# A change to a kernel

A Trainium2 kernel in Tile for eight cores. Each change is traced through the code before it is run; then its result is given, and at the end why.

## The inputs

From the reference program:

~~~python
kernel_name = 'mk_seq_postln_d1_jaxref_r8_c85992'
~~~

The reference program's inputs, by name, type and shape, before any split over the cores:

~~~text
L0_attn_h: bfloat16 [4, 1024, 128]
L0_attn_ln_w: bfloat16 [2, 128]
L0_attn_ln_b: bfloat16 [2, 128]
L0_attn_Wk: bfloat16 [2, 128, 128]
L0_attn_Wv: bfloat16 [2, 128, 128]
L0_attn_Wr: bfloat16 [2, 128, 128]
L0_attn_Wo: bfloat16 [2, 128, 128]
L0_ffn_router_w: bfloat16 [128, 8]
L0_ffn_router_b: bfloat16 [8]
L0_ffn_w_c_fc: bfloat16 [8, 128, 512]
L0_ffn_b_c_fc: bfloat16 [8, 1, 512]
L0_ffn_w_gate: bfloat16 [8, 128, 512]
L0_ffn_b_gate: bfloat16 [8, 1, 512]
L0_ffn_w_c_proj: bfloat16 [8, 512, 128]
L0_ffn_b_c_proj: bfloat16 [8, 1, 128]
~~~

## The kernel

This version passes the check below.

~~~python
import numpy as np
import concourse.bass as bass
import concourse.tile as tile
from concourse import mybir
from concourse.replica_groups import get_cc_xor_peer_info
F32 = mybir.dt.float32
F16 = mybir.dt.float16
BF16 = mybir.dt.bfloat16
ALU = mybir.AluOpType
ACTF = mybir.ActivationFunctionType
AX = mybir.AxisListType
ENG = mybir.EngineType
NE = 4
CAP = 307
CP = 308
SP_ = 384
D = 128
CH = 256
NCH = 2
NT = 8
def input_shard_spec():
    batch = ("core_a", "core_b")
    return {
        "L0_attn_h": (batch, "hbm", None),
        "L0_ffn_w_c_fc": ("hbm", None, None),
        "L0_ffn_b_c_fc": ("hbm", None, None),
        "L0_ffn_w_gate": ("hbm", None, None),
        "L0_ffn_b_gate": ("hbm", None, None),
        "L0_ffn_w_c_proj": ("hbm", None, None),
        "L0_ffn_b_c_proj": ("hbm", None, None),
    }
class Env:
    pass
class Ordered:
    def __init__(self, tc, eng):
        self.tc, self.eng = tc, eng
    def __getattr__(self, name):
        f = getattr(self.eng, name)
        return lambda *a, **k: self.tc.keep_in_program_order(f(*a, **k))
def kernel(tc, ins, outs):
    nc = tc.nc
    g = Env()
    g.out = outs[0]
    with (
        tc.sbuf_pool(name="const", bufs=1) as cp,
        tc.sbuf_pool(name="work", bufs=3) as wp,
        tc.tile_pool(name="dram", bufs=1, space=bass.MemoryType.DRAM) as dp,
    ):
        g.cp, g.wp, g.dp = cp, wp, dp
        _load(tc, nc, ins, g)
        with tc.collective(replica_groups=[list(range(8))], shared_outs=g.shared, sems=8) as cc:
            with tc.psum_pool(name="ps1", bufs=1) as pp:
                _mix(tc, nc, cc, g, pp)
            with tc.psum_pool(name="ps2", bufs=1, reuse_waits="tile") as pp:
                _moe(tc, nc, cc, g, pp)
def _load(tc, nc, ins, g):
    cp = g.cp
    nc.scalar.preload_act_table_set("natural_log_exp_and_others")
    hb = g.hb = cp.tile([128, NCH, 2, D], BF16, name="hb")
    hsrc = ins["L0_attn_h"][0].rearrange("(c p j) d -> p c j d", c=NCH, p=128)
    nc.sync.dma_start(out=hb[:, 0], in_=hsrc[:, 0])
    nc.scalar.dma_start(out=hb[:, 1], in_=hsrc[:, 1])
    w_raw = g.w_raw = cp.tile([128, 4, 2, D], BF16, name="w_raw")
    def wload(eng, k, nm):
        eng.dma_start(out=w_raw[:, k], in_=ins[nm].rearrange("l e d -> e l d"))
    fvec = g.fvec = cp.tile([32, D], BF16, name="fvec")
    lnw = g.lnw = cp.tile([128, 2, D], BF16, name="lnw")
    lnb = g.lnb = cp.tile([128, 2, D], BF16, name="lnb")
    idx = g.idx = cp.tile([128, 2 * CH], F32, name="idx")
    nc.gpsimd.memset(lnb[:], 0.0)
    one2 = g.one2 = cp.tile([128, 128], BF16, name="one2")
    nc.gpsimd.memset(one2[:], 1.0)
    nc.gpsimd.iota(idx[:], pattern=[[1, 2 * CH]], base=1, channel_multiplier=0, allow_small_or_imprecise_dtypes=True)
    nc.sync.dma_start(out=lnw[:].rearrange("p l d -> p (l d)"), in_=ins["L0_attn_ln_w"][:, :].flatten().partition_broadcast(128))
    wload(nc.scalar, 1, "L0_attn_Wv")
    wload(nc.sync, 0, "L0_attn_Wk")
    wload(nc.scalar, 2, "L0_attn_Wr")
    nc.sync.dma_start(out=lnb[0:1].rearrange("p l d -> p (l d)"), in_=ins["L0_attn_ln_b"][:, :].flatten().unsqueeze(0))
    wload(nc.sync, 3, "L0_attn_Wo")
    nc.sync.dma_start(out=fvec[0:16], in_=ins["L0_ffn_b_c_fc"].rearrange("e o (t p) -> (e o t) p", p=128))
    nc.sync.dma_start(out=fvec[16:32], in_=ins["L0_ffn_b_gate"].rearrange("e o (t p) -> (e o t) p", p=128))
    rw = cp.tile([128, 8], BF16, name="rw")
    rb = g.rb = cp.tile([128, 8], BF16, name="rb")
    nc.sync.dma_start(out=rw[:], in_=ins["L0_ffn_router_w"][:, :])
    nc.sync.dma_start(out=rb[:], in_=ins["L0_ffn_router_b"][:].partition_broadcast(128))
    pid_s = nc.sync.partition_id()
    h4 = (pid_s % 2) * 4
    g.hs = (1 - pid_s % 2, pid_s % 2)
    rwl = g.rwl = cp.tile([128, 2, NE], BF16, name="rwl")
    rbl = g.rbl = cp.tile([128, 2, NE], BF16, name="rbl")
    wfc = g.wfc = cp.tile([128, NE, 512], BF16, name="wfc")
    wga = g.wga = cp.tile([128, NE, 512], BF16, name="wga")
    wpr = g.wpr = cp.tile([128, NE, 4, D], BF16, name="wpr")
    nc.sync.dma_start(out=wga[:], in_=ins["L0_ffn_w_gate"].rearrange("e c h -> c e h"))
    nc.sync.dma_start(out=wfc[:], in_=ins["L0_ffn_w_c_fc"].rearrange("e c h -> c e h"))
    for k, o4 in enumerate((h4, 4 - h4)):
        nc.sync.dma_start(out=rwl[:, k], in_=ins["L0_ffn_router_w"][:, bass.ds(o4, 4)])
        nc.sync.dma_start(out=rbl[:, k], in_=ins["L0_ffn_router_b"][bass.ds(o4, 4)].partition_broadcast(128))
    bpr = g.bpr = cp.tile([128, D], BF16, name="bpr")
    gT = g.gT = cp.tile([128, 2, 512], BF16, name="gT")
    pin = g.pin = tc.keep_in_program_order
    g.carry = [cp.tile([128, 1], F32, name="carry%d" % l) for l in range(2)]
    for l in range(2):
        nc.gpsimd.memset(g.carry[l][:], 0.0)
    identf = g.identf = cp.tile([128, 128], F32, name="identf")
    nc.gpsimd.memset(identf[:], 0.0)
    nc.gpsimd.affine_select(out=identf[:], in_=identf[:], compare_op=ALU.not_equal, fill=1.0, base=0,
                            pattern=[[-1, 128]], channel_multiplier=1)
    identb = g.identb = cp.tile([128, 128], BF16, name="identb")
    nc.gpsimd.memset(identb[:], 0.0)
    nc.gpsimd.affine_select(out=identb[:], in_=identb[:], compare_op=ALU.not_equal, fill=1.0, base=0,
                            pattern=[[-1, 128]], channel_multiplier=1)
    zf = g.zf = cp.tile([128, 512], BF16, name="zf")
    g.zf_ins = g.pin(nc.vector.memset(zf[:], 0.0))
    eps = g.eps = cp.tile([128, 1], F32, name="eps")
    pin(nc.vector.memset(eps[:], 1e-5))
    decay = g.decay = cp.tile([128, CH], F32, name="decay")
    for k in range(2):
        pin(nc.vector.memset(decay[:, k * D:(k + 1) * D], 0.95))
    g.hv4 = (nc.vector.partition_id() % 2) * 4
    identh = g.identh = cp.tile([128, 128], F16, name="identh")
    nc.gpsimd.tensor_copy(identh[:], identf[:])
    nc.gpsimd.memset(bpr[:], 0.0)
    lows = g.lows = cp.tile([128, 128], BF16, name="lows")
    nc.gpsimd.memset(lows[:], 0.0)
    g.lgp = cp.tile([128, NT, 8], F32, name="lgp")
    g.x1a = cp.tile([128, NT, D], BF16, name="x1a")
    g.recv1 = [cp.tile([128, 2 * D], BF16, name="recv1_%d" % c) for c in range(2)]
    g.recv2 = [cp.tile([128, 8, 2 * D], BF16, name="recv2_%d" % c) for c in range(2)]
    g.shared = [g.carry[0][:], g.carry[1][:], g.lgp[:], g.x1a[:], g.recv1[0][:], g.recv1[1][:], g.recv2[0][:], g.recv2[1][:]]
    g.wpr_load = lambda: nc.sync.dma_start(out=wpr[:], in_=ins["L0_ffn_w_c_proj"].rearrange("e (t p) c -> p e t c", p=128))
    nc.sync.dma_start(out=bpr[4:8], in_=ins["L0_ffn_b_c_proj"].rearrange("e o c -> (e o) c"))
    g.rw = rw
def _late_consts(tc, nc, g):
    cp, lows = g.cp, g.lows
    P = Ordered(tc, nc.gpsimd)
    P.affine_select(out=lows[:], in_=lows[:], compare_op=ALU.is_gt, fill=-1.0, base=0, pattern=[[1, 128]],
                    channel_multiplier=-1)
    iot = g.iot = cp.tile([128, CP], F16, name="iot")
    P.iota(iot[:], pattern=[[1, CP]], base=0, channel_multiplier=0, allow_small_or_imprecise_dtypes=True)
    sidx = g.sidx = cp.tile([128, 5], F32, name="sidx")
    P.iota(sidx[:, 0:3], pattern=[[128, 3]], base=0, channel_multiplier=1, allow_small_or_imprecise_dtypes=True)
    P.iota(sidx[:, 3:5], pattern=[[128, 2]], base=64, channel_multiplier=1, allow_small_or_imprecise_dtypes=True)
    P.iota(sidx[64:128, 2:3], pattern=[[0, 1]], base=0, channel_multiplier=1, allow_small_or_imprecise_dtypes=True)
    P.affine_select(out=sidx[0:64, 2:3], in_=sidx[0:64, 2:3], compare_op=ALU.is_gt, fill=-7.0, base=CAP - 256,
                    pattern=[[0, 1]], channel_multiplier=-1)
    P.affine_select(out=sidx[:, 4:5], in_=sidx[:, 4:5], compare_op=ALU.is_gt, fill=-7.0, base=CAP - 192,
                    pattern=[[0, 1]], channel_multiplier=-1)
    rmask = g.rmask = cp.tile([128, NE, 2 * NT], BF16, name="rmask")
    P.memset(rmask[:], 1.0)
    P.memset(rmask[:, :, 0:1], 0.0)
    g.a = []
    for e in range(NE):
        a = cp.tile([128, 4, SP_], BF16, name="a%d" % e)
        if e % 2:
            P.memset(a[:, :, 0:64], 0.0)
            P.memset(a[:, :, 64 + CAP:SP_], 0.0)
        else:
            P.memset(a[:, :, CAP:SP_], 0.0)
        g.a.append(a)
def _gate_consts(tc, nc, g):
    cp, P = g.cp, Ordered(tc, nc.gpsimd)
    low = -1e30
    msk = cp.tile([128, 2, 2, 5, 8], F32, name="msk")
    P.memset(msk[:, 0], low)
    P.memset(msk[:, 1], 0.0)
    for v, x in ((0, 0.0), (1, low)):
        for pr in range(2):
            P.memset(msk[:, v, pr, 0:2, 2 * pr:2 * pr + 1], x)
            P.memset(msk[:, v, pr, 3:5, 2 * pr + 1:2 * pr + 2], x)
            P.memset(msk[0:64, v, pr, 2, 2 * pr:2 * pr + 1], x)
            P.memset(msk[64:128, v, pr, 2, 2 * pr + 1:2 * pr + 2], x)
    gc = g.gc = cp.tile([128, 2, 2, 5, 8], F32, name="gc")
    rb = g.rbl[:].rearrange("p k e -> p (k e)").unsqueeze(1).to_broadcast([128, 20, 8])
    P.tensor_tensor(gc[:].rearrange("p v q t e -> p (v q t) e"), msk[:].rearrange("p v q t e -> p (v q t) e"), rb, ALU.add)
def _slot_consts(tc, nc, g):
    cp, P = g.cp, Ordered(tc, nc.gpsimd)
    P.memset(g.gT[:], 0.0)
    xd = g.xd = cp.tile([128, NE, SP_], BF16, name="xd")
    for e in range(NE):
        if e % 2:
            P.memset(xd[:, e, 0:64], 0.0)
            P.memset(xd[:, e, 64 + CAP:SP_], 0.0)
        else:
            P.memset(xd[:, e, CAP:SP_], 0.0)
class _Stats:
    def __init__(self, tc, nc, wp, g, n):
        self.tc, self.nc, self.g = tc, nc, g
        self.st = wp.tile([128, n, 6], F32, name="st")
        self.mv = wp.tile([128, n, 2], F32, name="mv")
        self.ve = wp.tile([128, n], F32, name="ve")
        self.rs = wp.tile([128, n], F32, name="rs")
        self.pin = tc.keep_in_program_order
    def bn(self, i, src):
        return self.pin(self.nc.vector.bn_stats(self.st[:, i], src))
    def aggr(self, i, n=1):
        for k in range(i, i + n):
            x = self.pin(self.nc.vector.bn_aggr(self.mv[:, k], self.st[:, k]))
        return x
    def root(self, i, n):
        act = self.nc.scalar.activation
        self.pin(act(self.ve[:, i:i + n], self.mv[:, i:i + n, 1], ACTF.Ln, bias=self.g.eps[:, 0:1]))
        return self.pin(act(self.rs[:, i:i + n], self.ve[:, i:i + n], ACTF.Exp, scale=-0.5))
    def root_act(self, i, n):
        return self.pin(self.nc.scalar.activation(self.ve[:, i:i + n], self.mv[:, i:i + n, 1], ACTF.Sqrt, bias=self.g.eps[:, 0:1]))
    def recip(self, i, n):
        self.pin(self.nc.vector.reciprocal(self.rs[:, i:i + n], self.ve[:, i:i + n]))
def _neg_mean(nc, wp, pin, mv, rs):
    n = rs.shape[1]
    nm = wp.tile([128, n], F32, name="nm")
    pin(nc.vector.scalar_tensor_tensor(nm[:], mv[:, :, 0], -1.0, rs[:], ALU.mult, ALU.mult))
    return nm
def _mix(tc, nc, cc, g, pp):
    cp, wp = g.cp, g.wp
    hb, identf, identb, decay = g.hb, g.identf, g.identb, g.decay
    def psT(name, shape=(128, 512), dt=F32):
        return pp.tile(list(shape), dt, name=name, tag="T", bufs=3)
    def psK(name, shape=(128, 512), dt=F32):
        return pp.tile(list(shape), dt, name=name, tag="K", bufs=2)
    def psW(name, shape=(128, 512), dt=F32):
        return pp.tile(list(shape), dt, name=name, tag="W", bufs=2)
    pin = g.pin
    F = pp.tile([128, 512], F32, name="F", tag="F", bufs=1)
    dk = cp.tile([128, 2 * CH], F32, name="dk")
    pin(nc.scalar.activation(dk[:], g.idx[:], ACTF.Copy, scale=-float(np.log(0.95))))
    def fill(after, n):
        for _ in range(n):
            m = nc.tensor.matmul(F[:], lhsT=g.zf[:, 0:128], rhs=g.zf[:], start=True, stop=True)
            tc.add_manual_dep(m.ins, after.ins.name, mybir.DependencyInfo(mybir.DependencyClass.Sync,
                                                                         mybir.DependencyReason.DATA), reason="fill")
            pin(m)
    g.fill = fill
    fill(g.zf_ins, 7)
    x1f = g.x1f = cp.tile([128, 4, D], F32, name="x1f")
    W = [psW("W%d" % c) for c in range(NCH)]
    Wx = [w[:, 0:272].rearrange("p (j d) -> p j d", j=2) for w in W]
    Wv, zv = [w[:, :, 0:D] for w in Wx], [w[:, :, D:136] for w in Wx]
    V, A, mm, tr = nc.vector, nc.scalar, nc.tensor.matmul, nc.tensor.transpose
    wT = cp.tile([128, 3, 2, D], BF16, name="wT")
    woT = cp.tile([128, 2, 136], F32, name="woT")
    wo32 = cp.tile([128, 2, D], F32, name="wo32")
    neg = cp.tile([128, 128], BF16, name="neg")
    rwc = cp.tile([128, 8], F32, name="rwc")
    rw2 = cp.tile([128, 2, 8], F16, name="rw2")
    hT = cp.tile([128, 4, D], BF16, name="hT")
    pin(A.activation(neg[:], g.one2[:], ACTF.Copy, scale=-1.0 / D))
    pw = psT("pw", (128, 1024), BF16)
    pwv = pw[:, 0:768].rearrange("p (k l d) -> p k l d", k=3, l=2)
    def wtr(ks):
        for k in ks:
            for l in range(2):
                pin(tr(pwv[:, k, l], g.w_raw[:, k, l], identb[:]))
    wtr((1, 0))
    def normed(l):
        src = [hb[:, c] if l == 0 else Wv[c] for c in range(NCH)]
        t = _Stats(tc, nc, wp, g, 4)
        xc = wp.tile([128, NCH, 2, D], F32, name="xc")
        xn = wp.tile([128, NCH, 2, D], F32, name="xn")
        pt = [psT("pt"), psT("pt")]
        def center(i):
            c, j = divmod(i, 2)
            pin(V.scalar_tensor_tensor(xc[:, c, j], src[c][:, j], t.mv[:, i, 0:1], g.lnw[:, l], ALU.subtract, ALU.mult))
        def scaled(i):
            c, j = divmod(i, 2)
            if i < 2:
                pin(A.activation(xn[:, c, j], xc[:, c, j], ACTF.Copy, scale=t.rs[:, i:i + 1]))
            else:
                pin(V.tensor_scalar(xn[:, c, j], xc[:, c, j], t.rs[:, i:i + 1], None, ALU.mult))
        t.bn(0, src[0][:, 0])
        k = t.bn(1, src[0][:, 1])
        if l:
            fill(k, 3)
        t.aggr(0, 2)
        t.root(0, 2)
        t.bn(2, src[1][:, 0])
        center(0)
        k = t.bn(3, src[1][:, 1])
        if l:
            fill(k, 2)
        center(1)
        t.aggr(2, 2)
        scaled(0)
        scaled(1)
        t.root(2, 2)
        center(2)
        center(3)
        scaled(2)
        scaled(3)
        if l == 0:
            _late_consts(tc, nc, g)
        else:
            _gate_consts(tc, nc, g)
        for c in range(NCH):
            ptv = pt[c][:, 0:CH].rearrange("d (p j) -> d j p", j=2)
            for j in range(2):
                pin(tr(ptv[:, j], xn[:, c, j], identf[:]))
                pin(mm(ptv[:, j], lhsT=g.lnb[:, l], rhs=g.one2[:], start=False, stop=True, skip_group_check=True))
            if l == 0 and c == 0:
                wtr((2,))
                pin(V.tensor_copy(wT[:, :, 0], pwv[:, :, 0]))
        return pt
    def kvr(l, pt):
        hi = [wp.tile([128, CH], F16, name="hi") for c in range(NCH)]
        lo = [wp.tile([128, CH], F16, name="lo") for c in range(NCH)]
        pk = [psK("pk") for c in range(NCH)]
        for c in range(NCH):
            pin(A.activation(hi[c][:], pt[c][:, 0:CH], ACTF.Copy))
            pin(V.tensor_tensor(lo[c][:], pt[c][:, 0:CH], hi[c][:], ALU.subtract))
        dst = [[pk[c][:, 0:CH], pk[c][:, CH:2 * CH], pt[c][:, CH:2 * CH]] for c in range(NCH)]
        def part(c, k, x, first, last):
            pin(mm(dst[c][k], lhsT=wT[:, k, l], rhs=x[c][:], start=first, stop=last, skip_group_check=True))
        for c in range(NCH):
            for k in (1, 0):
                part(c, k, hi, k == 1, False)
            if c:
                part(0, 2, hi, True, False)
                part(0, 2, lo, False, True)
            for k in (1, 0):
                part(c, k, lo, False, True)
        part(1, 2, hi, True, False)
        part(1, 2, lo, False, True)
        return dst
    def gates(l, kvs, rp):
        ex = [wp.tile([128, CH], F32, name="ex") for c in range(NCH)]
        lg = [wp.tile([128, CH], F32, name="lg") for c in range(NCH)]
        th = [wp.tile([128, CH], F32, name="th") for c in range(NCH)]
        ld = [wp.tile([128, CH], F32, name="ld") for c in range(NCH)]
        q = [wp.tile([128, CH], F32, name="q", bufs=4) for c in range(NCH)]
        def ex_(c):
            pin(A.activation(ex[c][:], kvs[c][2], ACTF.Exp, scale=-1.0))
        def lg_(c):
            pin(A.activation(lg[c][:], ex[c][:], ACTF.Ln, bias=1.0))
            g.q = pin(nc.gpsimd.tensor_tensor(ld[c][:], lg[c][:], dk[:, c * CH:(c + 1) * CH], ALU.add))
        def th_(c):
            g.th = pin(A.activation(th[c][:], lg[c][:], ACTF.Exp, scale=-1.0))
        def q_(c):
            g.th = pin(A.activation(q[c][:], ld[c][:], ACTF.Exp, scale=-1.0))
        vs = [evac(kvs[0][1])]
        ex_(0)
        vs.append(evac(kvs[1][1]))
        if l == 0:
            pin(A.activation(rwc[:], rp, ACTF.Copy))
            pin(A.activation(rw2[:, 0], rp, ACTF.Copy, scale=2.0))
            for k in range(2):
                pin(mm(wr[:, k], lhsT=wo32[:, k], rhs=rwc[:], start=True, stop=True))
        lg_(0)
        ex_(1)
        lg_(1)
        th_(0)
        th_(1)
        if l == 0:
            pin(A.activation(woT[:, :, D:136], wr, ACTF.Copy))
        q_(0)
        q_(1)
        return vs, list(zip(th, q))
    def evac(v):
        vs = wp.tile([128, CH], F32, name="vs")
        g.last = pin(A.activation(vs[:], v, ACTF.Copy))
        return vs
    def prod(k, v, vs):
        kv = wp.tile([128, CH], F32, name="kv")
        g.last = pin(V.tensor_tensor(kv[:], k, vs[:], ALU.mult))
        return kv
    def scan(kv, S_prev):
        S = wp.tile([128, CH], F32, name="S", bufs=4)
        init = 0.0 if S_prev is None else S_prev[:, CH - 1:CH]
        g.last = pin(V.tensor_tensor_scan(S[:], decay[:, 0:CH], kv[:], init, ALU.mult, ALU.add))
        return S
    def gated(th, S):
        y0 = wp.tile([128, CH], F32, name="y0", bufs=4)
        g.last = pin(V.tensor_tensor(y0[:], th[:], S[:], ALU.mult))
        return y0
    def back(l, c, y0, q):
        y = wp.tile([128, CH], F32, name="y")
        g.y = pin(V.scalar_tensor_tensor(y[:], q[:], g.carry[l][:], y0[:], ALU.mult, ALU.add))
        yv = y[:].rearrange("e (p j) -> e j p", j=2)
        for j in range(2):
            pin(mm(Wx[c][:, j], lhsT=yv[:, j], rhs=woT[:, l], start=False, stop=True, skip_group_check=True))
    def carry(l, S):
        for arm in tc.SwitchCoreId([ENG.Pool]):
            r = arm.logical % 8
            peer = get_cc_xor_peer_info(arm.logical, 1, node_id_4=arm.node_id_4)
            if r % 2 == 0:
                cc.remote_dma(g.carry[l][:], S[:, CH - 1:CH], remote_sem=cc.sems[l], pid=peer.peer_pid,
                              routing_id=peer.peer_routing_id, dma_engine_mask=peer.peer_dma_mask)
            else:
                cc.wait_inc(cc.sems[l], bin(peer.peer_dma_mask).count("1"), acquire=[g.carry[l][:]])
    wr = W[1][:, 304:320].rearrange("p (l e) -> p l e", l=2)
    for l in range(2):
        pt = normed(l)
        S, yq = [None] * NCH, [None] * NCH
        kvs = kvr(l, pt)
        if l == 0:
            for k in range(2):
                pin(tr(pw[:, 768 + k * 128:896 + k * 128], g.w_raw[:, 3, k], identb[:]))
        if l == 0:
            rp = W[1][:, 288:296]
            pin(A.activation(wo32[:], g.w_raw[:, 3], ACTF.Copy, scale=0.05))
            pin(mm(rp, lhsT=identb[:], rhs=g.rw[:], start=True, stop=False))
            pin(mm(rp, lhsT=neg[:], rhs=g.rw[:], start=False, stop=True))
        vs, gt = gates(l, kvs, rp)
        if l == 0:
            ph = psK("ph", (128, 1024), BF16)
            for i in range(4):
                pin(tr(ph[:, i * 128:(i + 1) * 128], hb[:, i // 2, i % 2], identb[:]))
            pin(A.activation(woT[:, :, 0:D], pw[:, 768:1024].rearrange("p (l d) -> p l d", l=2), ACTF.Copy, scale=0.05))
        fill(g.last, 2)
        if l == 0:
            for c in range(NCH):
                pin(mm(Wv[c], lhsT=identb[:], rhs=hb[:, c], start=True, stop=False, skip_group_check=True))
        for c in range(NCH):
            S[c] = scan(prod(kvs[c][0], kvs[c][1], vs[c]), S[c - 1] if c else None)
        fill(g.last, 2)
        with tc.issue_after(g.q.ins):
            carry(l, S[NCH - 1])
        if l == 0:
            pin(A.activation(hT[:].rearrange("p i d -> p (i d)"), ph[:, 0:512], ACTF.Copy))
            pin(A.activation(wT[:, :, 1], pwv[:, :, 1], ACTF.Copy))
            with tc.issue_after(g.q.ins):
                _slot_consts(tc, nc, g)
        else:
            for c in range(NCH):
                pin(mm(Wv[c], lhsT=identb[:], rhs=hb[:, c], start=False, stop=False, skip_group_check=True))
            for i in range(4):
                for k in range(2):
                    pin(mm(zv[i // 2][:, i % 2], lhsT=hT[:, i], rhs=rw2[:, k], start=False, stop=False, skip_group_check=True))
        for c in range(NCH):
            yq[c] = (gated(gt[c][0], S[c]), gt[c][1])
            if c and l == 0:
                m = g.wpr_load()
                tc.add_manual_dep(m.ins, g.last.ins.name, mybir.DependencyInfo(mybir.DependencyClass.Sync,
                                                                              mybir.DependencyReason.DATA), reason="late load")
        for c in range(NCH):
            back(l, c, *yq[c])
        if l == 0:
            with tc.issue_after(g.y.ins):
                pin(V.scalar_tensor_tensor(rw2[:, 1], rwc[:], 2.0, rw2[:, 0], ALU.mult, ALU.subtract))
    hv4 = g.hv4
    fcols = g.fcols = cp.tile([128, 32], F32, name="fcols")
    pf = psK("pf", (128, 1024), BF16)
    nc.tensor.transpose(pf[:, 0:32], g.fvec[:], identb[0:32, 0:32])
    nc.scalar.activation(fcols[:], pf[:, 0:32], ACTF.Copy)
    with tc.issue_after(g.th.ins):
        pin(nc.scalar.preload_act_table_set("sqrt_and_others"))
    x1o = g.x1a[:, bass.ds((nc.scalar.partition_id() % 2) * 4, 4)]
    t = _Stats(tc, nc, wp, g, 4)
    x = wp.tile([128, NCH, 2, D], F32, name="x2")
    mv, rs = t.mv, t.rs
    zr = wp.tile([128, 4, 8], F32, name="zr")
    def scaled(c):
        i = slice(2 * c, 2 * c + 2)
        pin(V.tensor_tensor(zr[:, i], zv[c], rs[:, i].unsqueeze(2).to_broadcast([128, 2, 8]), ALU.mult))
    t.bn(0, Wv[0][:, 0])
    t.bn(1, Wv[0][:, 1])
    t.aggr(0, 2)
    t.root_act(0, 2)
    t.bn(2, Wv[1][:, 0])
    t.bn(3, Wv[1][:, 1])
    k = t.aggr(2, 2)
    t.root_act(2, 2)
    fill(k, 3)
    t.recip(0, 2)
    scaled(0)
    t.recip(2, 2)
    scaled(1)
    for c in range(NCH):
        pin(A.activation(x[:, c], Wv[c], ACTF.Copy))
    k = pin(V.tensor_tensor(g.lgp[:, bass.ds(hv4, 4)], zr[:], g.rb[:].unsqueeze(1).to_broadcast([128, 4, 8]), ALU.add))
    fill(k, 5)
    nm = _neg_mean(nc, wp, pin, mv, rs)
    for i in range(4):
        k = pin(A.activation(x1o[:, i], x[:, i // 2, i % 2], ACTF.Identity, bias=nm[:, i:i + 1], scale=rs[:, i:i + 1]))
    def swap(sem, pairs, acquire):
        for arm in tc.SwitchCoreId([ENG.Pool]):
            peer = get_cc_xor_peer_info(arm.logical, 1, node_id_4=arm.node_id_4)
            dst, src = pairs(arm.logical % 2)
            cc.remote_dma(dst, src, remote_sem=sem, pid=peer.peer_pid, routing_id=peer.peer_routing_id,
                          dma_engine_mask=peer.peer_dma_mask)
            cc.wait_inc(sem, bin(peer.peer_dma_mask).count("1"), acquire=acquire)
    def own(buf):
        def pairs(h):
            v = buf[:, 4 * h:4 * h + 4].rearrange("p i d -> p (i d)")
            return v, v
        return pairs
    swap(cc.sems[2], own(g.lgp), [g.lgp[:]])
    swap(cc.sems[3], own(g.x1a), [g.x1a[:]])
    for i in range(4):
        with tc.issue_after(k.ins):
            k = pin(A.activation(x1f[:, i], x[:, i // 2, i % 2], ACTF.Identity, bias=nm[:, i:i + 1], scale=rs[:, i:i + 1]))
def _moe(tc, nc, cc, g, pp):
    cp, wp, dp = g.cp, g.wp, g.dp
    lgp, identh, x1f, fcols = g.lgp, g.identh, g.x1f, g.fcols
    x1b = [g.x1a[:, i] for i in range(NT)]
    def psA(name, shape=(128, 512), dt=F32):
        return pp.tile(list(shape), dt, name=name, tag="A", bufs=3)
    def psB(name, shape=(128, 512), dt=F32):
        return pp.tile(list(shape), dt, name=name, tag="B", bufs=3)
    O = [pp.tile([128, 2, 2, D], F32, name="O%d" % c, tag="O%d" % c, bufs=1) for c in range(2)]
    def fill(after, n):
        for _ in range(n):
            m = nc.tensor.matmul(O[0][:], lhsT=g.zf[:, 0:128], rhs=g.zf[:], start=True, stop=False, skip_group_check=True)
            tc.add_manual_dep(m.ins, after.ins.name, mybir.DependencyInfo(mybir.DependencyClass.Sync,
                                                                         mybir.DependencyReason.DATA), reason="fill")
            pin(m)
    pin = g.pin
    V, A = nc.vector, nc.scalar
    pin(A.preload_act_table_set("silu_and_others"))
    pin(nc.tensor.matmul(O[1][:], lhsT=g.zf[:, 0:128], rhs=g.hb[:], start=True, stop=False, skip_group_check=True))
    def addx1(i):
        pin(nc.tensor.matmul(O[i // 2][:, 1, i % 2], lhsT=g.identf[:], rhs=x1f[:, i], start=False, stop=False, skip_group_check=True))
    def small(shape, name, dt=F32):
        return cp.tile([128, *shape], dt, name=name)
    oh = small([NE, 2, NT], "oh", BF16)
    bc4 = lambda a: a.unsqueeze(2).to_broadcast([128, NT, NE])
    hv4 = g.hv4
    mx8 = small([NT, 8], "mx8")
    for i in range(NT):
        k = pin(V.max(mx8[:, i], lgp[:, i]))
        if i == 0:
            fill(k, 2)
    m1, m2 = mx8[:, :, 0], mx8[:, :, 1]
    pin(V.tensor_tensor(oh[:, :, 0].rearrange("p e i -> p i e"), lgp[:, :, bass.ds(hv4, NE)], bc4(m1), ALU.is_equal))
    pin(V.tensor_tensor(oh[:, :, 1].rearrange("p e i -> p i e"), lgp[:, :, bass.ds(hv4, NE)], bc4(m2), ALU.is_equal))
    ohe = oh[:].rearrange("p e k i -> p e (k i)")
    ohv = ohe.rearrange("p e (q j) -> p e q j", j=2)
    pi = small([NE, 2 * NT], "pi", BF16)
    pin(V.tensor_tensor_scan(pi[:].rearrange("p e q -> p (e q)"), g.rmask[:].rearrange("p e q -> p (e q)"),
                             ohe.rearrange("p e q -> p (e q)"), 0.0, ALU.mult, ALU.add))
    dm = small([NT], "dm")
    pth = small([NT], "pth")
    pin(V.tensor_tensor(dm[:], m1, m2, ALU.subtract))
    pb = psB("pbase")
    pbv = pb[:, 0:64].rearrange("p (e q j) -> p j e q", j=2, q=8)
    half = lambda j: ohv[:, :, :, j]
    for j in range(2):
        for i in range(2):
            pin(nc.tensor.matmul(pbv[:, j], lhsT=g.lows[:], rhs=half(i), start=(i + j == 0), stop=False, skip_group_check=True))
    pin(nc.tensor.matmul(pbv[:, 1], lhsT=g.identb[:], rhs=half(0), start=False, stop=False, skip_group_check=True))
    for j in range(2):
        pin(nc.tensor.matmul(pbv[:, j], lhsT=g.one2[:], rhs=pi[:].rearrange("p e (q j) -> p e q j", j=2)[:, :, :, 1], start=False,
                             stop=True, skip_group_check=True))
    cm = small([NE, 2, NT], "cm")
    flat = lambda a: a[:].rearrange("p e k i -> p (e k i)")
    k = nc.vector.scalar_tensor_tensor(flat(cm), pb[:, 0:64], 1.0, flat(oh), ALU.add, ALU.mult)
    addx1(0)
    posd = small([NE, NT], "posd")
    pin(V.scalar_tensor_tensor(posd[:], cm[:, :, 0], -1.0, cm[:, :, 1], ALU.add, ALU.add))
    pg = small([NE, NT], "pg", F16)
    drow = dp.tile([NE, 2, 512], F16, name="drow")
    grow = dp.tile([2, NE, 2, 512], BF16, name="grow")
    def rows(dst, src, ident, n, dt, name):
        pt = psB("prow", (n, 1024), dt)
        pin(nc.tensor.transpose(pt[:, 0:128], src, ident))
        sb = cp.tile([n, 128], dt, name=name)
        pin(nc.scalar.activation(sb[:], pt[:, 0:128], ACTF.Copy))
        nc.sync.dma_start(out=dst, in_=sb[:])
    pos = cp.tile([128, NE, 2, 512], F16, name="pos")
    def positions():
        rows(drow.rearrange("e h (i p) -> (e h i) p", p=128), pg[:].rearrange("p e i -> p (e i)"), identh[:], 32, F16, "prw")
        for pr in range(2):
            for s, h in enumerate(g.hs):
                src = drow[2 * pr:2 * pr + 2, bass.ds(h, 1)].rearrange("e h t -> e (h t)")
                nc.sync.dma_start(out=pos[:, 2 * pr:2 * pr + 2, s], in_=src.partition_broadcast(128))
    gT = g.gT
    p12 = small([2, NT], "p12")
    g12 = small([NE, 2, NT], "g12")
    gg = small([2, NE, NT], "gg", BF16)
    def over_a():
        pin(nc.scalar.activation(pth[:], dm[:], ACTF.Tanh, scale=0.5))
    def over_b():
        pin(V.tensor_scalar(p12[:, 0], pth[:], 0.5, 0.5, ALU.mult, ALU.add))
        pin(V.tensor_scalar(p12[:, 1], pth[:], -0.5, 0.5, ALU.mult, ALU.add))
    def over_c():
        pin(V.tensor_tensor(g12[:].rearrange("p e k i -> p e (k i)"), ohe,
                            p12[:].rearrange("p k i -> p (k i)").unsqueeze(1).to_broadcast([128, NE, 2 * NT]), ALU.mult))
    def over_d():
        pin(V.tensor_tensor(gg[:, 1], g12[:, :, 0], g12[:, :, 1], ALU.add))
    def over_e():
        pin(V.scalar_tensor_tensor(gg[:, 0], posd[:], float(CAP) - 1.5, gg[:, 1], ALU.is_gt, ALU.mult))
    def over_f():
        rows(grow.rearrange("q e h (i p) -> (q e h i) p", p=128), gg[:].rearrange("p q e i -> p (q e i)"), g.identb[:], 64, BF16, "grw")
        for s, h in enumerate(g.hs):
            nc.sync.dma_start(out=gT[4:8, s], in_=grow[1, :, bass.ds(h, 1)].rearrange("e h t -> e (h t)"))
    Sm = cp.tile([128, NE, NT, CP], BF16, name="Sm")
    xd = g.xd
    P = cp.tile([128, 2, 5, 2, 512], BF16, name="P")
    gs = cp.tile([128, 2, 5], F32, name="gs")
    def onehot(e, i, eng=None):
        x = (eng or V).tensor_scalar(Sm[:, e, i], g.iot[:], posd[:, e, i:i + 1], None, ALU.is_equal)
        if eng is None:
            pin(x)
    acc = {}
    def dispatch(e, i):
        if i == 0:
            acc[e] = psB("acc")
        pin(nc.tensor.matmul(acc[e][:, 0:CAP], lhsT=x1b[i], rhs=Sm[:, e, i, 0:CAP], start=(i == 0), stop=(i == NT - 1)))
    def dispatched(e):
        off = 64 * (e % 2)
        pin(nc.scalar.activation(xd[:, e, off:off + CAP], acc[e][:, 0:CAP], ACTF.Copy))
    us = {}
    def hidden(n):
        e, t = divmod(n, 4)
        off = 64 * (e % 2)
        pga = psA("pga")
        ph = psA("ph")
        pin(nc.tensor.matmul(pga[:, 0:CAP], lhsT=g.wga[:, e, t * 128:(t + 1) * 128], rhs=xd[:, e, off:off + CAP], start=True, stop=True))
        pin(nc.tensor.matmul(ph[:, 0:CAP], lhsT=g.wfc[:, e, t * 128:(t + 1) * 128], rhs=xd[:, e, off:off + CAP], start=True, stop=True))
        gsb = wp.tile([128, CP], F32, name="gsb")
        pin(nc.scalar.activation(gsb[:, 0:CAP], pga[:, 0:CAP], ACTF.Identity, bias=fcols[:, 16 + n:17 + n]))
        u = us[n] = wp.tile([128, CP], F32, name="u")
        pin(V.scalar_tensor_tensor(u[:, 0:CAP], ph[:, 0:CAP], fcols[:, n:n + 1], gsb[:, 0:CAP], ALU.add, ALU.mult))
    def silu(n):
        e, t = divmod(n, 4)
        off = 64 * (e % 2)
        pin(nc.scalar.activation(g.a[e][:, t, off:off + CAP], us[n][:, 0:CAP], ACTF.Silu))
    sg = {}
    def gates_a(pr):
        pgs = psB("pgs")
        parts = (((0, 0),), ((0, 1),), ((0, 2), (1, 0)), ((1, 1),), ((1, 2),))
        for ti, part in enumerate(parts):
            for n, (eo, ch) in enumerate(part):
                pin(nc.tensor.matmul(pgs[:, ti * 8:ti * 8 + 8], lhsT=xd[:, 2 * pr + eo, ch * 128:(ch + 1) * 128],
                                     rhs=g.rwl[:].rearrange("p k e -> p (k e)"), start=(n == 0), stop=(n == len(part) - 1)))
        zb = wp.tile([128, 2, 5, 8], F32, name="zb")
        pin(V.tensor_tensor(zb[:].rearrange("p v t e -> p v (t e)"), pgs[:, 0:40].unsqueeze(1).to_broadcast([128, 2, 40]),
                            g.gc[:, :, pr].rearrange("p v t e -> p v (t e)"), ALU.add))
        sg[pr] = zb
    def gates_b(pr):
        mx = wp.tile([128, 2, 5], F32, name="mx")
        pin(V.tensor_reduce(mx[:], sg[pr][:], AX.X, ALU.max))
        sg[pr] = mx
    def gates_c(pr):
        df = wp.tile([128, 5], F32, name="df")
        pin(V.tensor_tensor(df[:], sg[pr][:, 0], sg[pr][:, 1], ALU.subtract))
        sg[pr] = df
    def gates_t(pr):
        df = sg[pr]
        tg = wp.tile([128, 5], F32, name="tg")
        pin(nc.scalar.activation(tg[:], df[:], ACTF.Tanh, scale=0.5))
        sg[pr] = tg
    def gates_d(pr):
        pin(V.tensor_scalar(gs[:, pr], sg[pr][:], 0.5, 0.5, ALU.mult, ALU.add))
    prow = ((0, 0, 128, 0), (1, 0, 128, 0), (2, 0, 64, 0), (2, 64, 128, 1), (3, 0, 128, 1), (4, 0, 128, 1))
    def pbuild(pr, k, eng=None):
        ti, r0, r1, eo = prow[k]
        x = (eng or V).tensor_scalar(P[r0:r1, pr, ti], pos[r0:r1, 2 * pr + eo], g.sidx[r0:r1, ti:ti + 1],
                                     gs[r0:r1, pr, ti:ti + 1], ALU.is_equal, ALU.mult)
        if eng is None:
            pin(x)
    def last(pr, odd):
        row, ti = (114, 4) if odd else (50, 2)
        for s, h in enumerate(g.hs):
            nc.sync.dma_start(out=P[row:row + 1, pr, ti, s], in_=grow[0, 2 * pr + odd:2 * pr + odd + 1, bass.ds(h, 1)].rearrange("e h t -> e (h t)"))
    v = lambda p, i: p[:, i * 128:(i + 1) * 128]
    o = [cp.tile([128, 5, D], BF16, name="o%d" % pr) for pr in range(2)]
    po = {}
    def project(e, t):
        pr, odd = divmod(e, 2)
        if not odd and t == 0:
            po[pr] = (psB("po1"), psB("po2"))
        po1, po2 = po[pr]
        tiles = ((v(po2, 0), False), (v(po2, 1), False), (v(po2, 2), False)) if odd else \
            ((v(po1, 0), True), (v(po1, 1), False), (v(po2, 0), True))
        for n, (dst, first) in enumerate(tiles):
            pin(nc.tensor.matmul(dst, lhsT=g.a[e][:, t, n * 128:(n + 1) * 128], rhs=g.wpr[:, e, t], start=first and t == 0,
                                 stop=(t == 3), skip_group_check=True))
    def projected(e):
        pr, odd = divmod(e, 2)
        po1, po2 = po[pr]
        if odd:
            pin(nc.scalar.activation(o[pr][:, 2:5], po2[:, 0:384].rearrange("p (c d) -> p c d", c=3), ACTF.Copy))
        else:
            pin(nc.scalar.activation(o[pr][:, 0:2], po1[:, 0:256].rearrange("p (c d) -> p c d", c=2), ACTF.Copy))
    def combine(pr, tiles, halves=(0, 1), part=range(4)):
        for s in halves:
            for i in part:
                for ti in tiles:
                    pin(nc.tensor.matmul(O[i // 2][:, s, i % 2], lhsT=P[:, pr, ti, s, i * 128:(i + 1) * 128], rhs=o[pr][:, ti], start=False,
                                         stop=(pr == 1 and ti == 4), skip_group_check=True))
    def biases(s):
        for i in range(4):
            pin(nc.tensor.matmul(O[i // 2][:, s, i % 2], lhsT=gT[:, s, i * 128:(i + 1) * 128], rhs=g.bpr[:], start=False, stop=False,
                                 skip_group_check=True))
    onehot(0, 7, nc.gpsimd)
    onehot(1, 6, nc.gpsimd)
    onehot(1, 7, nc.gpsimd)
    for i in range(NT):
        onehot(3, i, nc.gpsimd)
    for i in range(NT):
        if i < 7:
            onehot(0, i)
        dispatch(0, i)
        if i == 0:
            pin(V.tensor_copy(pg[:], posd[:]))
    over_a()
    dispatched(0)
    positions()
    for i in range(6):
        onehot(1, i)
        if i > 1:
            (over_b, over_c, over_d, over_e)[i - 2]()
    for i in range(2):
        dispatch(1, i)
    for n in range(16):
        hidden(n)
        if n:
            silu(n - 1)
        if n < 4:
            onehot(2, 2 * n)
            onehot(2, 2 * n + 1)
        if n < 2:
            for i in range(2 + 3 * n, 5 + 3 * n):
                dispatch(1, i)
        if n == 1:
            over_f()
        if n == 2:
            dispatched(1)
        if 2 <= n < 6:
            dispatch(2, 2 * (n - 2))
            dispatch(2, 2 * (n - 2) + 1)
        if 3 <= n < 6:
            addx1(n - 2)
        if n == 3:
            gates_a(0)
        if n == 4:
            gates_b(0)
            gates_c(0)
        if n == 5:
            gates_t(0)
            gates_d(0)
            pbuild(0, 4, nc.gpsimd)
        if n == 6:
            dispatched(2)
        if 6 <= n < 10:
            pbuild(0, (2, 5, 0, 1)[n - 6])
            dispatch(3, 2 * (n - 6))
            dispatch(3, 2 * (n - 6) + 1)
        if n == 6:
            last(0, 0)
        if n == 7:
            last(0, 1)
            project(0, 0)
            project(0, 1)
        if n == 8:
            project(0, 2)
            project(0, 3)
        if n == 9:
            projected(0)
            project(1, 0)
            project(1, 1)
        if n == 10:
            dispatched(3)
            pbuild(0, 3)
            project(1, 2)
            project(1, 3)
            combine(0, (0,))
        if n == 11:
            projected(1)
            gates_a(1)
            gates_b(1)
            gates_c(1)
            combine(0, (1,))
        if n == 12:
            gates_t(1)
            gates_d(1)
            pbuild(1, 4, nc.gpsimd)
            pbuild(1, 2)
            last(1, 0)
            biases(0)
            combine(0, (2,))
        if n == 13:
            pbuild(1, 5)
            last(1, 1)
            project(2, 0)
            project(2, 1)
        if n == 14:
            pbuild(1, 0)
            combine(0, (3,))
        if n == 15:
            pbuild(1, 1)
            pbuild(1, 3)
            project(2, 2)
            project(2, 3)
            projected(2)
            combine(0, (4,))
            project(3, 0)
            project(3, 1)
            biases(1)
            project(3, 2)
            combine(1, (0,), (0,))
    silu(15)
    project(3, 3)
    projected(3)
    combine(1, (0,), (1,))
    combine(1, (1,))
    pb16 = cp.tile([128, 4, D], BF16, name="pb16")
    combine(1, (2, 3, 4), (0,), (0, 1))
    pin(A.activation(pb16[:, 0:2], O[0][:, 0], ACTF.Copy))
    pin(A.preload_act_table_set("sqrt_and_others"))
    combine(1, (2, 3, 4), (0,), (2, 3))
    pin(V.tensor_copy(pb16[:, 2:4], O[1][:, 0]))
    combine(1, (2, 3, 4), (1,))
    s1 = (cc.sems[4], cc.sems[7])
    for arm in tc.SwitchCoreId([ENG.Pool]):
        peer = get_cc_xor_peer_info(arm.logical, 1, node_id_4=arm.node_id_4)
        for c in range(2):
            cc.remote_dma(g.recv1[c][:], pb16[:, 2 * c:2 * c + 2].rearrange("p i d -> p (i d)"), remote_sem=s1[c],
                          pid=peer.peer_pid, routing_id=peer.peer_routing_id, dma_engine_mask=peer.peer_dma_mask)
        for c in range(2):
            cc.wait_inc(s1[c], bin(peer.peer_dma_mask).count("1"), acquire=[g.recv1[c][:]])
    of = g.out.rearrange("b (h c p j) d -> c p (b h) (j d)", h=2, c=2, p=128)
    yo = [cp.tile([128, 2, D], BF16, name="yo%d" % c) for c in range(2)]
    z = cp.tile([128, 2, 2, D], F32, name="z")
    zc = cp.tile([128, 2, 2, D], F32, name="zc")
    t = _Stats(tc, nc, wp, g, 4)
    def total(c):
        pin(V.tensor_tensor(z[:, c].rearrange("p j d -> p (j d)"), O[c][:, 1].rearrange("p j d -> p (j d)"), g.recv1[c][:], ALU.add))
    def center(c):
        for j in range(2):
            pin(V.tensor_scalar(zc[:, c, j], z[:, c, j], t.mv[:, 2 * c + j, 0:1], None, ALU.subtract))
    def emit(c):
        i = 2 * c
        pin(A.activation(yo[c][:, 0], zc[:, c, 0], ACTF.Copy, scale=t.rs[:, i:i + 1]))
        pin(V.tensor_scalar(yo[c][:, 1], zc[:, c, 1], t.rs[:, i + 1:i + 2], None, ALU.mult))
    oc = cp.tile([128, 2 * D], F32, name="oc")
    pin(A.activation(oc[:], O[1][:, 1].rearrange("p j d -> p (j d)"), ACTF.Copy))
    nc.gpsimd.tensor_tensor(z[:, 1].rearrange("p j d -> p (j d)"), oc[:], g.recv1[1][:], ALU.add)
    total(0)
    t.bn(0, z[:, 0, 0])
    t.bn(1, z[:, 0, 1])
    t.aggr(0, 2)
    t.root_act(0, 2)
    center(0)
    t.recip(0, 2)
    t.bn(2, z[:, 1, 0])
    emit(0)
    t.bn(3, z[:, 1, 1])
    t.aggr(2, 2)
    t.root_act(2, 2)
    center(1)
    t.recip(2, 2)
    emit(1)
    for c in range(2):
        for arm in tc.SwitchCoreId([ENG.Pool, ENG.SP] + [ENG.Activation] * c):
            r = arm.logical % 8
            tot = 0
            if r:
                peer = get_cc_xor_peer_info(arm.logical, r, node_id_4=arm.node_id_4)
                cc.remote_dma(g.recv2[c][:, r], yo[c][:].rearrange("p j d -> p (j d)"), remote_sem=cc.sems[5 + c],
                              pid=peer.peer_pid, routing_id=peer.peer_routing_id, dma_engine_mask=peer.peer_dma_mask)
            else:
                (nc.scalar if c else nc.sync).dma_start(out=of[c, :, 0], in_=yo[c][:].rearrange("p j d -> p (j d)"))
                for q in range(1, 8):
                    peer = get_cc_xor_peer_info(arm.logical ^ q, q, node_id_4=arm.node_id_4)
                    tot += bin(peer.peer_dma_mask).count("1")
                cc.wait_inc(cc.sems[5 + c], tot, acquire=[g.recv2[c][:]])
                nc.sync.dma_start(out=of[c, :, 1:8], in_=g.recv2[c][:, 1:8])
~~~

## The check

Each version is built for the chip and then run in the instruction-level simulator with its race detector on. The run must end, and the outputs must be finite and agree with the reference within bounds. A version can fail by a data race, a semaphore race, a deadlock, NaN or inf, wrong values, a read of memory that it has not written, or a refusal by the build. The simulator fills memory that was never written with NaN and refuses most reads of bytes that still belong to an earlier tile. Tile gives a tile its slot at its first write; tiles of one tag take their slots in the order in which the code first writes them, while other ready work may be reordered; a deadlock over slots is found when the kernel is built.

## Change 1, to the kernel above

~~~diff
--- before.py
+++ after.py
@@ -112,6 +112,8 @@
                             pattern=[[-1, 128]], channel_multiplier=1)
     zf = g.zf = cp.tile([128, 512], BF16, name="zf")
     g.zf_ins = g.pin(nc.vector.memset(zf[:], 0.0))
+    g.b80 = cp.tile([128, 1], F32, name="b80")
+    nc.gpsimd.memset(g.b80[:], 80.0)
     eps = g.eps = cp.tile([128, 1], F32, name="eps")
     pin(nc.vector.memset(eps[:], 1e-5))
     decay = g.decay = cp.tile([128, CH], F32, name="decay")
@@ -326,8 +328,11 @@
         th = [wp.tile([128, CH], F32, name="th") for c in range(NCH)]
         ld = [wp.tile([128, CH], F32, name="ld") for c in range(NCH)]
         q = [wp.tile([128, CH], F32, name="q", bufs=4) for c in range(NCH)]
+        rl = [wp.tile([128, CH], F32, name="rl") for c in range(NCH)]
+        def rl_(c):
+            pin(A.activation(rl[c][:], kvs[c][2], ACTF.Relu, bias=g.b80[:, 0:1]))
         def ex_(c):
-            pin(A.activation(ex[c][:], kvs[c][2], ACTF.Exp, scale=-1.0))
+            pin(A.activation(ex[c][:], rl[c][:], ACTF.Exp, bias=g.b80[:, 0:1], scale=-1.0))
         def lg_(c):
             pin(A.activation(lg[c][:], ex[c][:], ACTF.Ln, bias=1.0))
             g.q = pin(nc.gpsimd.tensor_tensor(ld[c][:], lg[c][:], dk[:, c * CH:(c + 1) * CH], ALU.add))
@@ -336,8 +341,10 @@
         def q_(c):
             g.th = pin(A.activation(q[c][:], ld[c][:], ACTF.Exp, scale=-1.0))
         vs = [evac(kvs[0][1])]
+        rl_(0)
+        vs.append(evac(kvs[1][1]))
         ex_(0)
-        vs.append(evac(kvs[1][1]))
+        rl_(1)
         if l == 0:
             pin(A.activation(rwc[:], rp, ACTF.Copy))
             pin(A.activation(rw2[:, 0], rp, ACTF.Copy, scale=2.0))
@@ -345,8 +352,8 @@
                 pin(mm(wr[:, k], lhsT=wo32[:, k], rhs=rwc[:], start=True, stop=True))
         lg_(0)
         ex_(1)
+        th_(0)
         lg_(1)
-        th_(0)
         th_(1)
         if l == 0:
             pin(A.activation(woT[:, :, D:136], wr, ACTF.Copy))
~~~

### Trace

1. Hunks in order.
   - `_load`: new `g.b80`, a [128,1] F32 tile in pool "const", filled with 80.0 by an unpinned GpSimd memset.
   - `gates`: new `rl`, two [128,256] F32 tiles per layer from pool "work" (bufs=3, tag "rl").
   - `rl_(c)` reads PSUM `kvs[c][2]`, that is `pt[c][:, 256:512]`, and `ex_(c)` now reads `rl[c]`.
   - The ScalarE order becomes evac 0, rl 0, evac 1, ex 0, rl 1.
   - `th_(0)` moves ahead of `lg_(1)`.
   - No semaphore, PSUM tag or DMA is touched.

2. Does the algebra still give exp(-r)? The Trainium skill's ScalarE page states `out = func(scale * in + bias)`. So rl = max(r+80, 0) and ex = exp(80 - rl) = exp(-max(r, -80)). With r = 2, rl = 82 and ex = exp(-2). With r = -3, rl = 77 and ex = exp(3). With r = -100, rl = 0 and ex = exp(80), about 5.5e34, which is finite in fp32. No overflow is introduced in the exponential.

3. Who writes `b80` before `rl_(0)` reads it? `nc.gpsimd.memset(g.b80[:], 80.0)` covers all 128 partitions, under the same name, in `_load`, which is traced before `_mix`. Its reader is on another engine, and Tile derives that read-after-write wait from the tile access. The memset is unpinned but depends on nothing, so it cannot wait behind its own reader.

4. Are the operands legal? ScalarE reads PSUM fp32 and writes SBUF fp32 in `rl_`. The bias is a [128,1] F32 SBUF operand, the form already taken by `g.eps[:, 0:1]`, and the ScalarE page allows per-partition pointers for bias. `scale=-1.0` beside it is an immediate. These operands break no stated rule.

5. Is Relu in the active table set? `preload_act_table_set("natural_log_exp_and_others")` is active here, and the sqrt set is preloaded only after the last gate through `issue_after(g.th.ins)`. The Trainium skill's "ScalarE: Activation LUTs" page lists relu among the filler functions carried by every set. No switch is needed between Relu, Exp, Ln and Copy.

6. Slots of "rl": layer 0 first writes rl[0] to slot 0, then rl[1] to slot 1. Layer 1 writes rl[0] to slot 2; rl[1] then needs a released slot. Slot 0's sole reader was layer 0's `ex_(0)`, which precedes it on ScalarE. Within a layer, ex 0 comes before rl 1 and needs only rl 0. There is no cycle.

7. Could the earlier wait on `kvs[1][2]` deadlock? `rl_(1)` now stands before `rwc`. It waits for `part(1, 2, lo, False, True)`, the end of `kvr` on TensorE. Those matmuls need `hi`, `lo` and `wT`, all written earlier on ScalarE or VectorE. The `rp` matmuls come later on TensorE and need `neg` and `rw`; `wr` needs `wo32`, issued on ScalarE before `gates`, and `rwc`, issued after rl 1. Every edge points forward.

8. PSUM: `pt[c]` has tag "T", bufs=3. Layer 0 holds `pw`, `pt[0]` and `pt[1]`. Layer 1 needs two slots, and the layer 0 `pt` tiles are released after `rl_(0)` and `rl_(1)` instead of after `ex_`. The read covers columns 256 to 511, written by `part(c, 2, ...)` with start and then stop. The ScalarE read of that bank follows its tracked matmuls.

9. Does the reorder of `th_(0)` read stale data? The order is lg 0, ex 1, th 0, lg 1, th 1. `th_(0)` reads `lg[0]`, written two instructions earlier by `lg_(0)`, with Tile's dependency. `lg_(1)` reads `ex[1]`, written just before th 0. `g.q` still ends as the ld of c=1 and `g.th` as q 1, so both `issue_after` anchors are unchanged.

10. Space: three rl slots add 3 KiB and b80 a few bytes. Const tiles come to roughly 123 KiB (Sm 19.3, P 20, a 12, pos and recv2 8 each), work tiles to roughly 62 KiB, against about 208 KiB. The margin is near 20 KiB.

11. Precision: r+80 lies near 80, where an fp32 step is 7.6e-6, so r is moved by at most about 4e-6; 80 - rl then adds little. The gate changes by a few parts per million. Router logits shift by a similar size, so a flip of the second expert needs a near tie among the tokens. That is possible but improbable, and bf16 output rounding is far coarser.

12. Weighing: no race, cycle or unwritten read was found. The riskiest new access is the cross-engine read of `b80`, closed by the full memset in `_load`. The residual risk is a routing flip from the lost low bits of r. The forecast is a pass.

Verdict before the run: it passes the check (chance of passing: 90 in 100).

### Result

The version passed the check.

## Why change 1 passed

A near version produced NaN or inf:

~~~text
concourse.bass_interp.WorkerFailure: Worker process crashed during simulation: 1 (exit code 1), 2 (exit code 1), 3 (exit code 1), 4 (exit code 1), 5 (exit code 1), 6 (exit code 1), 7 (exit code 1), 8 (exit code 1)
Worker 1 raised bass_rust.NonfiniteError: dt.float32@pt_215_set+256:[[512, 128], [1, 256]]_acted has 16271 nonfinite elements, 49.6551513671875%
(The other workers' errors are in this exception's `raised`, and on stderr.)
~~~

From that version to this one:

~~~diff
--- before.py
+++ after.py
@@ -113,4 +113,6 @@
     zf = g.zf = cp.tile([128, 512], BF16, name="zf")
     g.zf_ins = g.pin(nc.vector.memset(zf[:], 0.0))
+    g.b80 = cp.tile([128, 1], F32, name="b80")
+    nc.gpsimd.memset(g.b80[:], 80.0)
     eps = g.eps = cp.tile([128, 1], F32, name="eps")
     pin(nc.vector.memset(eps[:], 1e-5))
@@ -327,6 +329,9 @@
         ld = [wp.tile([128, CH], F32, name="ld") for c in range(NCH)]
         q = [wp.tile([128, CH], F32, name="q", bufs=4) for c in range(NCH)]
+        rl = [wp.tile([128, CH], F32, name="rl") for c in range(NCH)]
+        def rl_(c):
+            pin(A.activation(rl[c][:], kvs[c][2], ACTF.Relu, bias=g.b80[:, 0:1]))
         def ex_(c):
-            pin(A.activation(ex[c][:], kvs[c][2], ACTF.Exp, scale=-2000.0))
+            pin(A.activation(ex[c][:], rl[c][:], ACTF.Exp, bias=g.b80[:, 0:1], scale=-1.0))
         def lg_(c):
             pin(A.activation(lg[c][:], ex[c][:], ACTF.Ln, bias=1.0))
@@ -337,6 +342,8 @@
             g.th = pin(A.activation(q[c][:], ld[c][:], ACTF.Exp, scale=-1.0))
         vs = [evac(kvs[0][1])]
+        rl_(0)
+        vs.append(evac(kvs[1][1]))
         ex_(0)
-        vs.append(evac(kvs[1][1]))
+        rl_(1)
         if l == 0:
             pin(A.activation(rwc[:], rp, ACTF.Copy))
@@ -346,6 +353,6 @@
         lg_(0)
         ex_(1)
+        th_(0)
         lg_(1)
-        th_(0)
         th_(1)
         if l == 0:
~~~

The change could most easily have broken at the exponential. `ex_` raises e to the negated receptance, `lg_` reads the result and `th_` reads that of `lg_`, in both layers, and the check fails a version in which an infinity appears.

It holds because `rl_` computes Relu(r + 80) and `ex_` computes Exp(80 - rl). The argument is therefore -max(r, -80) and never exceeds 80, which keeps exp near 5.5e34, below the fp32 limit of about 3.4e38. For r above -80 the value is still exp(-r), apart from rounding. The memset of `g.b80` and the calls `rl_(0)` and `rl_(1)`, each ahead of its `ex_`, supply both terms.

The near version read `kvs[c][2]` directly with `scale=-2000.0`. Any r below about -0.044 then passes 88.7 and overflows. The message names a `pt` tile at +256 with 256 columns on 128 partitions, which is `pt[c][:, CH:2 * CH]`, after the activation. Its 16271 nonfinite elements are 49.655% of 32768, in keeping with an r of which nearly half lies below that bound.

The deciding rule is `out = func(scale * in + bias)`, from the ScalarE skill page; the fp32 limit is arithmetic. The starting kernel had no clamp: `scale=-1.0` kept its arguments small enough on these inputs. `scale=-1.0` without `rl_` is that kernel's form and passed; `scale=-2000.0` with a clamp is not run.

On a chip. No chip run of this version is shown, and a pass in the simulator leaves that open.

The trace in hindsight. Step 2 decided it: the bounded argument, with exp(80) about 5.5e34. Only step 10's two subtotals are off: by the printed shapes the const tiles come to about 120 KiB, not 123, and the work tiles to about 66 KiB, not 62, so the total of about 186 KiB and the margin near 20 KiB still stand. The other recounts agree: `Sm` 19712 bytes, `P` 20480, `a` 12288, `pos` 8192 and both `recv2` tiles together 8192, and the fp32 step near 80 is 2^-17. The fourth `rl` tile needs a released slot, and slot 0 is free after layer 0's `ex_(0)`. The pass shows that no routing flip of step 11 broke the bounds for these inputs, and that the tiles of step 10 fit. No step rested on left-out lines.

To carry over. When an exponential's scale or input changes, compute the largest argument the code can deliver and compare it with about 88.7 for fp32. Where a clamp bounds it, check that the offset is undone exactly and that the clamp is written before the exponential reads it.
